# A change to a kernel

A Trainium2 kernel in Tile for eight cores. Each change is traced through the code before it is run; then its result is given, and at the end why.

## The reference

~~~python
import numpy as np
import jax
import jax.numpy as jnp
def _softmax(x, axis=-1):
    return jax.nn.softmax(x, axis=axis)
def _gelu(x):
    return jax.nn.gelu(x, approximate=True)
def _silu(x):
    return jax.nn.silu(x)
def _sigmoid(x):
    return jax.nn.sigmoid(x)
def _layernorm(x, axis=-1, eps=1e-05):
    m = jnp.mean(x, axis=axis, keepdims=True)
    v = jnp.var(x, axis=axis, keepdims=True)
    return (x - m) / jnp.sqrt(v + eps)
def _scatter_add(tgt, idx, src, axis=0):
    return tgt.at[idx].add(src)
def _segment_sum(src, seg, n):
    return jax.ops.segment_sum(src, seg, n)
kernel_name = 'mk_seq_postln_d1_jaxref_r8_eb6085'
def setup_float32(seed: int=0):
    np.random.seed(seed)
    _w = jnp.asarray
    def _L0_attn_setup():
        import jax, jax.numpy as jnp
        import numpy as np
        MAX_DIST = 8
        GUIDANCE_WEIGHT = 0.4
        EPS_MAG = 1e-06
        EPS_COS = 1e-08
        EPS_WSUM = 1e-08
        key = jax.random.key(0)
        k1, k2 = jax.random.split(key)
        embeddings = jax.random.normal(k1, (4, 256, 128), dtype=jnp.float32)
        guidance_trajectories = jax.random.normal(k2, (64, 128), dtype=jnp.float32)
        return {'embeddings': embeddings, 'guidance_trajectories': guidance_trajectories}
    _L0_attn_in = _L0_attn_setup()
    def _L0_ffn_setup():
        import jax, jax.numpy as jnp
        import numpy as np
        B, S, D, F, E = (4, 256, 128, 512, 8)
        LN_EPS = 1e-05
        key = jax.random.key(0)
        ks = jax.random.split(key, 6)
        sc = 0.02
        return {'x': jax.random.normal(ks[0], (B, S, D), dtype=jnp.float32), 'Wr': jax.random.normal(ks[1], (D, E), dtype=jnp.float32) * sc, 'br': jnp.zeros((E,), jnp.float32), 'ln_g': jnp.ones((D,), jnp.float32), 'ln_b': jnp.zeros((D,), jnp.float32), 'W1': jax.random.normal(ks[2], (E, D, F), dtype=jnp.float32) * sc, 'b1': jnp.zeros((E, F), jnp.float32), 'W2': jax.random.normal(ks[3], (E, F, D), dtype=jnp.float32) * sc, 'b2': jnp.zeros((E, D), jnp.float32)}
    _L0_ffn_in = _L0_ffn_setup()
    _d = {'L0_attn_embeddings': _L0_attn_in['embeddings'], 'L0_attn_guidance_trajectories': _L0_attn_in['guidance_trajectories'], 'L0_ffn_Wr': _L0_ffn_in['Wr'], 'L0_ffn_br': _L0_ffn_in['br'], 'L0_ffn_ln_g': _L0_ffn_in['ln_g'], 'L0_ffn_ln_b': _L0_ffn_in['ln_b'], 'L0_ffn_W1': _L0_ffn_in['W1'], 'L0_ffn_b1': _L0_ffn_in['b1'], 'L0_ffn_W2': _L0_ffn_in['W2'], 'L0_ffn_b2': _L0_ffn_in['b2']}
    _x0 = _d['L0_attn_embeddings']
    _d['L0_attn_embeddings'] = jax.random.normal(jax.random.fold_in(jax.random.key(0), 1), (16, 256, 128), dtype=_x0.dtype)
    del _x0
    return _d
def reference_float32(L0_attn_embeddings, L0_attn_guidance_trajectories, L0_ffn_Wr, L0_ffn_br, L0_ffn_ln_g, L0_ffn_ln_b, L0_ffn_W1, L0_ffn_b1, L0_ffn_W2, L0_ffn_b2):
    def _L0_attn_ref(embeddings, guidance_trajectories):
        import jax, jax.numpy as jnp
        import numpy as np
        MAX_DIST = 8
        GUIDANCE_WEIGHT = 0.4
        EPS_MAG = 1e-06
        EPS_COS = 1e-08
        EPS_WSUM = 1e-08
        B, S, D = embeddings.shape
        W = min(MAX_DIST, S - 1)
        diffs = embeddings[:, 1:, :] - embeddings[:, :-1, :]
        pos = jnp.arange(S)[:, None]
        k = jnp.arange(W)[None, :]
        idx = pos - W + k
        valid = (idx >= 0) & (pos >= 1)
        windows = diffs[:, jnp.clip(idx, 0, S - 2), :]
        w = jnp.minimum(pos, W)
        j = k - (W - w)
        lin = jnp.where(w > 1, 0.1 + 0.9 * j / jnp.maximum(w - 1, 1), 0.1)
        pos_weights = jnp.where(valid, lin, 0.0).astype(embeddings.dtype)
        mag = jnp.linalg.norm(windows, axis=-1, keepdims=True)
        is_valid_mag = mag > EPS_MAG
        normed = jnp.where(is_valid_mag, windows / jnp.where(is_valid_mag, mag, 1.0), 0.0)
        mag_weights = jnp.tanh(mag * 2.0)
        combined = pos_weights[None, :, :, None] * mag_weights
        g_norm = jnp.linalg.norm(guidance_trajectories, axis=-1)
        a_norm = jnp.linalg.norm(normed, axis=-1)
        dots = jnp.einsum('bswd,gd->bswg', normed, guidance_trajectories)
        sims = dots / (jnp.maximum(a_norm, EPS_COS)[..., None] * jnp.maximum(g_norm, EPS_COS))
        g_weights = jax.nn.softmax(sims * 2.0, axis=-1)
        influence = jnp.einsum('bswg,gd->bswd', g_weights, guidance_trajectories)
        blended = (1.0 - GUIDANCE_WEIGHT) * normed + GUIDANCE_WEIGHT * influence
        weight_sum = jnp.maximum(combined.sum(axis=2), EPS_WSUM)
        trajectories = (blended * combined).sum(axis=2) / weight_sum
        return trajectories
    def _L0_ffn_ref(x, Wr, br, ln_g, ln_b, W1, b1, W2, b2):
        import jax, jax.numpy as jnp
        import numpy as np
        B, S, D, F, E = (4, 256, 128, 512, 8)
        LN_EPS = 1e-05
        tokens_shape = x.shape[:-1]
        xt = x.reshape(-1, x.shape[-1])
        router_logits = xt @ Wr + br
        router_probs = jax.nn.softmax(router_logits, axis=-1)
        gates = jnp.max(router_probs, axis=-1, keepdims=True)
        idx = jnp.argmax(router_probs, axis=-1)
        onehot = jax.nn.one_hot(idx, E, dtype=xt.dtype)
        mu = jnp.mean(xt, axis=-1, keepdims=True)
        var = jnp.mean(jnp.square(xt - mu), axis=-1, keepdims=True)
        xn = (xt - mu) * jax.lax.rsqrt(var + LN_EPS) * ln_g + ln_b
        h = jnp.einsum('te,td,edf->tf', onehot, xn, W1) + b1[idx]
        h = jax.nn.relu(h)
        y = jnp.einsum('te,tf,efd->td', onehot, h, W2) + b2[idx]
        y = y * gates
        return y.reshape(tokens_shape + (y.shape[-1],))
    x = L0_attn_embeddings
    x = _layernorm(x + _L0_attn_ref(x, L0_attn_guidance_trajectories), axis=-1)
    x = _layernorm(x + _L0_ffn_ref(x, L0_ffn_Wr, L0_ffn_br, L0_ffn_ln_g, L0_ffn_ln_b, L0_ffn_W1, L0_ffn_b1, L0_ffn_W2, L0_ffn_b2), axis=-1)
    return x
_drawn_inputs = setup_float32
def setup_float32(seed=0):
    import zlib
    import numpy as np
    out = dict(_drawn_inputs(seed))
    spreads = {'L0_ffn_br': (0.0, 0.376),
     'L0_ffn_ln_g': (1.0, 0.6),
     'L0_ffn_ln_b': (0.0, 0.8),
     'L0_ffn_b1': (0.0, 0.8),
     'L0_ffn_b2': (0.0, 0.463)}
    factors = {'L0_ffn_Wr': 2.717, 'L0_ffn_W1': 4.831, 'L0_ffn_W2': 3.854}
    for name, (base, spread) in spreads.items():
        noise = np.random.default_rng([zlib.crc32(name.encode()), seed]).standard_normal(out[name].shape)
        drawn = base * np.exp(spread * noise) if base else spread * noise
        out[name] = jnp.asarray(drawn.astype(out[name].dtype))
    for name, factor in factors.items():
        out[name] = (out[name] * factor).astype(out[name].dtype)
    return out
def setup_inputs():
    return {k: jnp.asarray(v).astype(jnp.bfloat16) for k, v in setup_float32(0).items()}
def reference(**inputs):
    out = reference_float32(**{k: v.astype(jnp.float32) for k, v in inputs.items()})
    return jax.tree.map(lambda v: v.astype(jnp.bfloat16), out)
~~~

## The kernel

This version passes the check below.

~~~python
import numpy as np
import ml_dtypes
from concourse import mybir
import concourse.bass as bass
from concourse.libnrt import logical_to_physical_core_id, PhysicalAddress, get_dma_mask_from_physical
F32 = mybir.dt.float32
BF = mybir.dt.bfloat16
U32 = mybir.dt.uint32
ACT = mybir.ActivationFunctionType
ALU = mybir.AluOpType
AX = mybir.AxisListType
def input_shard_spec():
    return {"L0_attn_embeddings": (("core_a", "core_b", "hbm"), None, None)}
def _consts():
    bf = ml_dtypes.bfloat16
    eye = np.eye(128, dtype=np.float32)
    shift = np.zeros((128, 128), np.float32)
    for p in range(127):
        shift[p + 1, p] = 1.0
    at = np.zeros((256, 256), np.float32)
    rs = np.ones(256, np.float32)
    for s in range(1, 256):
        w = min(s, 8)
        rs[s] = 10.0 * (w - 1) if w > 1 else 10.0
        for k in range(w):
            at[s - w + k, s] = (w - 1) + 9 * k if w > 1 else 1.0
    a = at.reshape(128, 2, 128, 2).transpose(0, 1, 3, 2).reshape(128, 512)
    cb = np.concatenate([eye, -eye, shift, a], 1).astype(bf)
    cf = (1e-8 * rs.reshape(128, 2)).astype(np.float32)
    cf = np.concatenate([cf, np.tile(np.arange(8, dtype=np.float32), (128, 1))], 1)
    return cb, cf
def kernel(tc, ins, outs):
    nc = tc.nc
    x, g = ins["L0_attn_embeddings"], ins["L0_attn_guidance_trajectories"]
    out = outs[0]
    V, S, T, P = nc.vector, nc.scalar, nc.tensor, nc.gpsimd
    cb_np, cf_np = _consts()
    cb_d = nc.inline_tensor(cb_np, name="cb")
    cf_d = nc.inline_tensor(cf_np, name="cf")
    with (
        tc.sbuf_pool(name="k", bufs=1) as k,
        tc.sbuf_pool(name="w", bufs=2) as w,
        tc.psum_pool(name="pa", bufs=3) as pa,
        tc.psum_pool(name="ph", bufs=3) as ph,
        tc.psum_pool(name="py", bufs=2) as py,
    ):
        xt = k.tile([128, 2, 2, 128], BF, name="xt")
        nc.sync.dma_start(out=xt[:], in_=x.rearrange("b (p j) d -> p b j d", j=2))
        gsb = k.tile([64, 128], BF, name="gsb")
        nc.scalar.dma_start(out=gsb[:], in_=g[:, :])
        cb = k.tile([128, 896], BF, name="cb_sb")
        nc.scalar.dma_start(out=cb[:], in_=cb_d[:])
        cf = k.tile([128, 10], F32, name="cf_sb")
        nc.scalar.dma_start(out=cf[:], in_=cf_d[:])
        wr = k.tile([128, 8], BF, name="wr")
        nc.sync.dma_start(out=wr[:], in_=ins["L0_ffn_Wr"][:, :])
        brb = k.tile([128, 8], BF, name="brb")
        nc.scalar.dma_start(out=brb[:], in_=ins["L0_ffn_br"].rearrange("(o e) -> o e", o=1).broadcast_to([128, 8]))
        lg = k.tile([128, 2], BF, name="lg")
        nc.sync.dma_start(out=lg[:, 0:1], in_=ins["L0_ffn_ln_g"].rearrange("(p o) -> p o", o=1))
        nc.sync.dma_start(out=lg[:, 1:2], in_=ins["L0_ffn_ln_b"].rearrange("(p o) -> p o", o=1))
        b1 = k.tile([128, 8, 4], BF, name="b1")
        nc.sync.dma_start(out=b1[:], in_=ins["L0_ffn_b1"].rearrange("e (p c) -> p e c", c=4))
        b2 = k.tile([1, 8, 128], BF, name="b2")
        nc.sync.dma_start(out=b2[:], in_=ins["L0_ffn_b2"].rearrange("(o e) d -> o e d", o=1))
        w1 = k.tile([128, 8, 512], BF, name="w1")
        w2 = k.tile([128, 8, 4, 128], BF, name="w2")
        for q in range(2):
            nc.sync.dma_start(out=w1[:, 4 * q:4 * q + 4, :], in_=ins["L0_ffn_W1"][4 * q:4 * q + 4].rearrange("e d f -> d e f"))
            nc.sync.dma_start(out=w2[:, 4 * q:4 * q + 4], in_=ins["L0_ffn_W2"][4 * q:4 * q + 4].rearrange("e (p c) d -> p e c d", c=4))
        ident, nident, shift = cb[:, 0:128], cb[:, 128:256], cb[:, 256:384]
        at = cb[:, 384:896].rearrange("p (a j q) -> p a j q", a=2, j=2)
        epsr, iota8 = cf[:, 0:2], cf[:, 2:10]
        lgf = k.tile([128, 2], F32, name="lgf")
        V.tensor_copy(lgf[:], lg[:])
        b1f = k.tile([128, 8, 4], F32, name="b1f")
        V.tensor_copy(b1f[:], b1[:])
        brf = k.tile([128, 8], F32, name="brf")
        V.tensor_copy(brf[:], brb[:])
        mh = k.tile([128, 8], F32, name="mh")
        P.memset(mh[:], -0.5)
        ones = k.tile([128, 128], BF, name="ones")
        P.memset(ones[:], 1.0)
        every = k.tile([128, 2, 8, 256], BF, name="every")
        P.memset(every[:, :, 1:, :], 0.0)
        xTs = k.tile([128, 2, 2, 132], BF, name="xTs")
        P.memset(xTs[:, :, 0, 128:132], 0.0)
        junk = k.tile([128, 512], F32, name="junk")
        gss = k.tile([64, 2], F32, name="gss")
        S.activation(junk[0:64, 0:128], gsb[:], ACT.Square, accum_out=gss[:, 0:1])
        V.tensor_scalar(gss[:, 0:1], gss[:, 0:1], 1e-16, None, ALU.max)
        P.tensor_tensor(gss[:, 1:2], gss[:, 0:1], mh[0:64, 0:1], ALU.pow)
        gn = k.tile([64, 256], BF, name="gn")
        V.tensor_scalar(gn[:, 0:128], gsb[:], gss[:, 1:2], None, ALU.mult)
        ptg = pa.tile([128, 1024], BF, name="ptg", tag="A")
        T.transpose(ptg[:, 0:64], gn[:, 0:128], ident[0:64, 0:64])
        T.transpose(ptg[:, 64:128], gsb[:], ident[0:64, 0:64])
        gw = k.tile([128, 2, 72], BF, name="gw")
        gT = k.tile([128, 64], BF, name="gT")
        V.tensor_copy(gw[:, 0, 0:64], ptg[:, 0:64])
        V.tensor_copy(gw[:, 0, 64:72], wr[:])
        V.tensor_scalar(gw[:, 1, :], gw[:, 0, :], -1.0, None, ALU.mult)
        V.tensor_copy(gT[:], ptg[:, 64:128])
        psg = pa.tile([128, 512], F32, name="psg", tag="A")
        T.matmul(psg[0:64, 0:8], lhsT=gT[:], rhs=wr[:], start=True, stop=True)
        T.matmul(psg[:, 16:24], lhsT=ones[:], rhs=wr[:], start=True, stop=True)
        g4 = k.tile([64, 137], BF, name="g4")
        V.tensor_scalar(g4[:, 0:128], gsb[:], 0.4, None, ALU.mult)
        V.memset(g4[:, 128:129], 0.0)
        V.tensor_scalar(g4[:, 129:137], psg[0:64, 0:8], 0.4, None, ALU.mult)
        cw = k.tile([128, 8], F32, name="cw")
        V.tensor_scalar(cw[:], psg[:, 16:24], -1.0, None, ALU.mult)
        for h in range(2):
            pt = pa.tile([128, 1024], BF, name="pt", tag="A")
            for j in range(2):
                T.transpose(pt[:, 128 * j:128 * j + 128], xt[:, h, j, :], ident)
            V.tensor_copy(xTs[:, h, :, 0:128], pt[:, 0:256].rearrange("p (j q) -> p j q", j=2))
            pd = pa.tile([128, 512], F32, name="pd", tag="A")
            dif = pd[:, 0:256].rearrange("p (j d) -> p j d", j=2)
            for j in range(2):
                T.matmul(dif[:, j], lhsT=nident, rhs=xt[:, h, j, :], start=True, stop=False)
                T.matmul(dif[:, j], lhsT=(shift if j else ident), rhs=xt[:, h, 1 - j, :], start=False, stop=True)
            po = pa.tile([128, 512], F32, name="po", tag="A")
            dots = po[:, 0:144].rearrange("p (j c) -> p j c", j=2)
            for j in range(2):
                hi = xTs[:, h, 1, 0:128] if j == 0 else xTs[:, h, 0, 1:129]
                T.matmul(dots[:, j], lhsT=hi, rhs=gw[:, 0, :], start=True, stop=False)
                T.matmul(dots[:, j], lhsT=xTs[:, h, j, 0:128], rhs=gw[:, 1, :], start=False, stop=True)
            ss = w.tile([128, 2], F32, name="ss")
            for j in range(2):
                S.activation(junk[:, 0:128], dif[:, j], ACT.Square, accum_out=ss[:, j:j + 1])
            sc = w.tile([128, 2], F32, name="sc")
            V.tensor_scalar(sc[:], ss[:], 1e-19, None, ALU.max)
            iv = w.tile([128, 2], F32, name="iv")
            P.tensor_tensor(iv[:], sc[:], mh[:, 0:2], ALU.pow)
            mag = w.tile([128, 2], F32, name="mag")
            V.tensor_tensor(mag[:], ss[:], iv[:], ALU.mult)
            c = w.tile([128, 2], F32, name="c")
            S.activation(c[:], mag[:], ACT.Tanh, scale=2.0)
            inv = w.tile([128, 2], F32, name="inv")
            V.scalar_tensor_tensor(inv[:], ss[:], 1e-12, iv[:], ALU.is_gt, ALU.mult)
            cs = w.tile([128, 2], F32, name="cs")
            V.scalar_tensor_tensor(cs[:], c[:], 0.6, inv[:], ALU.mult, ALU.mult)
            cn = w.tile([128, 2, 137], BF, name="cn")
            for j in range(2):
                S.activation(cn[:, j, 0:128], dif[:, j], ACT.Copy, scale=cs[:, j:j + 1])
                V.tensor_scalar(cn[:, j, 129:137], dots[:, j, 64:72], cs[:, j:j + 1], None, ALU.mult)
            V.tensor_copy(cn[:, :, 128], c[:])
            nm = w.tile([128, 2], F32, name="nm")
            V.tensor_reduce(nm[:], dots[:, :, 0:64], AX.X, ALU.max, negate=True)
            i2 = w.tile([128, 2], F32, name="i2")
            V.tensor_scalar(i2[:], inv[:], 2.0, None, ALU.mult)
            bi = w.tile([128, 2], F32, name="bi")
            V.tensor_tensor(bi[:], nm[:], i2[:], ALU.mult)
            ex = w.tile([128, 2, 64], F32, name="ex")
            den = w.tile([128, 2], F32, name="den")
            for j in range(2):
                S.activation(ex[:, j], dots[:, j, 0:64], ACT.Exp, bias=bi[:, j:j + 1], scale=i2[:, j:j + 1], accum_out=den[:, j:j + 1])
            rd = w.tile([128, 2], F32, name="rd")
            V.reciprocal(rd[:], den[:])
            q = w.tile([128, 2], F32, name="q")
            V.tensor_tensor(q[:], rd[:], c[:], ALU.mult)
            Q = w.tile([128, 2, 64], BF, name="Q")
            for j in range(2):
                V.tensor_scalar(Q[:, j], ex[:, j], q[:, j:j + 1], None, ALU.mult)
            pn = pa.tile([128, 512], F32, name="pn", tag="A")
            num = pn[:, 0:274].rearrange("p (j c) -> p j c", j=2)
            xw = pn[:, 288:304].rearrange("p (j c) -> p j c", j=2)
            paq = pa.tile([128, 512], F32, name="paq", tag="A")
            for a in range(2):
                T.matmul(paq[0:64, 0:256], lhsT=Q[:, a], rhs=at[:, a].rearrange("p j q -> p (j q)"), start=(a == 0), stop=(a == 1))
            aq = w.tile([64, 2, 128], BF, name="aq")
            S.copy(aq[:], paq[0:64, 0:256].rearrange("p (j q) -> p j q", j=2))
            for j in range(2):
                T.matmul(xw[:, j], lhsT=xTs[:, h, j, 0:128], rhs=wr[:], start=True, stop=True, skip_group_check=True)
                T.matmul(num[:, j], lhsT=at[:, 0, j], rhs=cn[:, 0], start=True, stop=False, skip_group_check=True)
                T.matmul(num[:, j], lhsT=at[:, 1, j], rhs=cn[:, 1], start=False, stop=False, skip_group_check=True)
                T.matmul(num[:, j], lhsT=aq[:, j], rhs=g4[:], start=False, stop=True, skip_group_check=True)
            rw = w.tile([128, 2], F32, name="rw")
            V.tensor_tensor(rw[:], num[:, :, 128], epsr, ALU.max)
            V.reciprocal(rw[:], rw[:])
            z = w.tile([128, 2, 128], F32, name="z")
            zw = w.tile([128, 2, 8], F32, name="zw")
            st = w.tile([128, 2, 6], F32, name="st")
            mv = w.tile([128, 2, 2], F32, name="mv")
            for j in range(2):
                V.scalar_tensor_tensor(z[:, j], num[:, j, 0:128], rw[:, j:j + 1], xt[:, h, j, :], ALU.mult, ALU.add)
                V.bn_stats(st[:, j], z[:, j])
                V.bn_aggr(mv[:, j], st[:, j])
            xws = w.tile([128, 2, 8], F32, name="xws")
            V.tensor_copy(xws[:], xw)
            for j in range(2):
                V.scalar_tensor_tensor(zw[:, j], num[:, j, 129:137], rw[:, j:j + 1], xws[:, j], ALU.mult, ALU.add)
                V.scalar_tensor_tensor(zw[:, j], cw[:], mv[:, j, 0:1], zw[:, j], ALU.mult, ALU.add)
            vv = w.tile([128, 2, 2], F32, name="vv")
            V.tensor_scalar(vv[:, 0], mv[:, :, 1], 1e-5, None, ALU.add)
            V.tensor_scalar(vv[:, 1], mv[:, :, 1], 1.0 + 1e-5, 1e-10, ALU.mult, ALU.add)
            rr = w.tile([128, 2, 2], F32, name="rr")
            P.tensor_tensor(rr[:], vv[:], mh[:, 0:4].rearrange("p (a b) -> p a b", a=2), ALU.pow)
            x1 = w.tile([128, 2, 128], F32, name="x1")
            xn = w.tile([128, 2, 128], BF, name="xn")
            lo = w.tile([128, 2, 8], F32, name="lo")
            for j in range(2):
                V.tensor_scalar(xn[:, j], z[:, j], mv[:, j, 0:1], rr[:, 1, j:j + 1], ALU.subtract, ALU.mult)
                V.tensor_scalar(x1[:, j], z[:, j], mv[:, j, 0:1], rr[:, 0, j:j + 1], ALU.subtract, ALU.mult)
                V.scalar_tensor_tensor(lo[:, j], zw[:, j], rr[:, 0, j:j + 1], brf[:], ALU.mult, ALU.add)
            m8 = w.tile([128, 2, 8], F32, name="m8")
            x8 = w.tile([128, 2, 8], U32, name="x8")
            oh = w.tile([128, 2, 8], F32, name="oh")
            el = w.tile([128, 2, 8], F32, name="el")
            gd = w.tile([128, 2], F32, name="gd")
            ngm = w.tile([128, 2], F32, name="ngm")
            xi = w.tile([128, 2], F32, name="xi")
            for j in range(2):
                V.max(m8[:, j], lo[:, j])
                V.max_index(x8[:, j], m8[:, j], lo[:, j])
            V.tensor_copy(xi[:], x8[:, :, 0])
            V.tensor_scalar(ngm[:], m8[:, :, 0], -1.0, None, ALU.mult)
            for j in range(2):
                V.tensor_scalar(oh[:, j], iota8, xi[:, j:j + 1], None, ALU.is_equal)
                S.activation(el[:, j], lo[:, j], ACT.Exp, bias=ngm[:, j:j + 1], accum_out=gd[:, j:j + 1])
            gate = w.tile([128, 2], F32, name="gate")
            V.reciprocal(gate[:], gd[:])
            og = w.tile([128, 2, 8], F32, name="og")
            for j in range(2):
                V.tensor_scalar(og[:, j], oh[:, j], gate[:, j:j + 1], None, ALU.mult)
            pxn = pa.tile([128, 1024], BF, name="pxn", tag="A")
            for j in range(2):
                T.transpose(pxn[:, 128 * j:128 * j + 128], xn[:, j], ident)
            xnT = w.tile([128, 256], BF, name="xnT")
            V.tensor_scalar(xnT[:], pxn[:, 0:256], lgf[:, 0:1], lgf[:, 1:2], ALU.mult, ALU.add)
            for e in range(8):
                yp = py.tile([128, 512], F32, name="yp")
                y = yp[:, 0:256].rearrange("p (j d) -> p j d", j=2)
                hs = w.tile([128, 4, 256], BF, name="hs")
                for cc in range(2):
                    hp = ph.tile([128, 2, 256], F32, name="hp")
                    for c2 in range(2):
                        ch = 2 * cc + c2
                        T.matmul(hp[:, c2], lhsT=w1[:, e, ch::4], rhs=xnT[:], start=True, stop=True)
                        if c2 == 0:
                            S.activation(hs[:, ch], hp[:, c2], ACT.Relu, bias=b1f[:, e, ch:ch + 1])
                        else:
                            V.tensor_scalar(hs[:, ch], hp[:, c2], b1f[:, e, ch:ch + 1], 0.0, ALU.add, ALU.max)
                for j in range(2):
                    for ch in range(4):
                        T.matmul(y[:, j], lhsT=hs[:, ch, 128 * j:128 * j + 128], rhs=w2[:, e, ch, :], start=(ch == 0), stop=False, skip_group_check=True)
                    T.matmul(y[:, j], lhsT=ones[0:1, :], rhs=b2[:, e, :], start=False, stop=True, skip_group_check=True)
                for j in range(2):
                    V.scalar_tensor_tensor(x1[:, j], y[:, j], og[:, j, e:e + 1], x1[:, j], ALU.mult, ALU.add)
            st2 = w.tile([128, 2, 6], F32, name="st2")
            mv2 = w.tile([128, 2, 2], F32, name="mv2")
            for j in range(2):
                V.bn_stats(st2[:, j], x1[:, j])
                V.bn_aggr(mv2[:, j], st2[:, j])
            v3 = w.tile([128, 2], F32, name="v3")
            V.tensor_scalar(v3[:], mv2[:, :, 1], 1e-5, None, ALU.add)
            r3 = w.tile([128, 2], F32, name="r3")
            P.tensor_tensor(r3[:], v3[:], mh[:, 0:2], ALU.pow)
            for j in range(2):
                V.tensor_scalar(every[:, h, 0, 128 * j:128 * j + 128], x1[:, j], mv2[:, j, 0:1], r3[:, j:j + 1], ALU.subtract, ALU.mult)
        with tc.collective(replica_groups=[list(range(8))], shared_outs=[every[:]], sems=1) as cc:
            recv = cc.sems[0]
            for arm in tc.SwitchCoreId([mybir.EngineType.Pool], n=128):
                lgc = arm.logical
                r = lgc % 8
                tgt = logical_to_physical_core_id(lgc - r, 0, trn_type="TRN2")
                pa_ = PhysicalAddress.from_phys(tgt)
                if r:
                    mask = get_dma_mask_from_physical(arm.pa.phys, tgt)
                    for h in range(2):
                        cc.remote_dma(every[:, h, r, :], every[:, h, 0, :], remote_sem=recv, pid=pa_.pnc, routing_id=pa_.rid, dma_engine_mask=mask)
                else:
                    cc.wait_entry_barrier(synchronizes=[every[:]])
                    cc.wait_inc(recv, 2 * (16 * 3 + 8 * 4), acquire=[every[:]])
        ov = out.rearrange("(r b) (p j) d -> p b r (j d)", r=8, j=2)
        for h in range(2):
            nc.sync.dma_start(out=ov[:, h], in_=every[:, h])
~~~

## The check

Each version is built for the chip and then run in the instruction-level simulator with its race detector on. The run must end, and the outputs must be finite and agree with the reference within bounds. A version can fail by a data race, a semaphore race, a deadlock, NaN or inf, wrong values, a read of memory that it has not written, or a refusal by the build. The simulator fills memory that was never written with NaN and refuses most reads of bytes that still belong to an earlier tile. Tile gives a tile its slot at its first write; tiles of one tag take their slots in the order in which the code first writes them, while other ready work may be reordered; a deadlock over slots is found when the kernel is built.

## Change 1, to the kernel above

~~~diff
--- before.py
+++ after.py
@@ -25,10 +25,16 @@
         for k in range(w):
             at[s - w + k, s] = (w - 1) + 9 * k if w > 1 else 1.0
     a = at.reshape(128, 2, 128, 2).transpose(0, 1, 3, 2).reshape(128, 512)
-    cb = np.concatenate([eye, -eye, shift, a], 1).astype(bf)
+    e0 = np.zeros((128, 128), np.float32)
+    e0[0, 0] = 1.0
+    eye1 = eye - e0
+    cb = np.concatenate([eye, -eye, shift, eye1, e0, a], 1).astype(bf)
     cf = (1e-8 * rs.reshape(128, 2)).astype(np.float32)
-    cf = np.concatenate([cf, np.tile(np.arange(8, dtype=np.float32), (128, 1))], 1)
+    cf = np.concatenate([cf, np.arange(128, dtype=np.float32)[:, None], np.zeros((128, 1), np.float32)], 1)
     return cb, cf
+MASK_ON_EVAC = (0, 1, 2)
+ORDER = (0, 3, 4, 1, 5, 2, 6, 7)
+POOL_MASKED = (5, 6, 7)
 def kernel(tc, ins, outs):
     nc = tc.nc
     x, g = ins["L0_attn_embeddings"], ins["L0_attn_guidance_trajectories"]
@@ -40,114 +46,123 @@
     with (
         tc.sbuf_pool(name="k", bufs=1) as k,
         tc.sbuf_pool(name="w", bufs=2) as w,
-        tc.psum_pool(name="pa", bufs=3) as pa,
+        tc.sbuf_pool(name="hsp", bufs=4) as hsp,
+        tc.sbuf_pool(name="xmp", bufs=8) as xmp,
+        tc.psum_pool(name="pa", bufs=4) as pa,
         tc.psum_pool(name="ph", bufs=3) as ph,
-        tc.psum_pool(name="py", bufs=2) as py,
+        tc.psum_pool(name="py", bufs=1) as py,
     ):
         xt = k.tile([128, 2, 2, 128], BF, name="xt")
         nc.sync.dma_start(out=xt[:], in_=x.rearrange("b (p j) d -> p b j d", j=2))
         gsb = k.tile([64, 128], BF, name="gsb")
         nc.scalar.dma_start(out=gsb[:], in_=g[:, :])
-        cb = k.tile([128, 896], BF, name="cb_sb")
-        nc.scalar.dma_start(out=cb[:], in_=cb_d[:])
-        cf = k.tile([128, 10], F32, name="cf_sb")
-        nc.scalar.dma_start(out=cf[:], in_=cf_d[:])
+        cb = k.tile([128, 1152], BF, name="cb_sb")
+        nc.sync.dma_start(out=cb[:, 0:640], in_=cb_d[:, 0:640])
         wr = k.tile([128, 8], BF, name="wr")
         nc.sync.dma_start(out=wr[:], in_=ins["L0_ffn_Wr"][:, :])
-        brb = k.tile([128, 8], BF, name="brb")
-        nc.scalar.dma_start(out=brb[:], in_=ins["L0_ffn_br"].rearrange("(o e) -> o e", o=1).broadcast_to([128, 8]))
+        warm = k.tile([128, 2], F32, name="warm")
+        V.memset(warm[:], 0.0)
+        S.activation(warm[:, 1:2], warm[:, 0:1], ACT.Exp)
+        nc.sync.dma_start(out=cb[:, 640:1152], in_=cb_d[:, 640:1152])
         lg = k.tile([128, 2], BF, name="lg")
         nc.sync.dma_start(out=lg[:, 0:1], in_=ins["L0_ffn_ln_g"].rearrange("(p o) -> p o", o=1))
         nc.sync.dma_start(out=lg[:, 1:2], in_=ins["L0_ffn_ln_b"].rearrange("(p o) -> p o", o=1))
-        b1 = k.tile([128, 8, 4], BF, name="b1")
-        nc.sync.dma_start(out=b1[:], in_=ins["L0_ffn_b1"].rearrange("e (p c) -> p e c", c=4))
-        b2 = k.tile([1, 8, 128], BF, name="b2")
-        nc.sync.dma_start(out=b2[:], in_=ins["L0_ffn_b2"].rearrange("(o e) d -> o e d", o=1))
+        b1 = k.tile([1, 8, 512], BF, name="b1")
+        nc.sync.dma_start(out=b1[:], in_=ins["L0_ffn_b1"].rearrange("(o e) f -> o e f", o=1))
         w1 = k.tile([128, 8, 512], BF, name="w1")
         w2 = k.tile([128, 8, 4, 128], BF, name="w2")
         for q in range(2):
             nc.sync.dma_start(out=w1[:, 4 * q:4 * q + 4, :], in_=ins["L0_ffn_W1"][4 * q:4 * q + 4].rearrange("e d f -> d e f"))
+        cf = k.tile([128, 4], F32, name="cf_sb")
+        nc.sync.dma_start(out=cf[:], in_=cf_d[:])
+        brb = k.tile([128, 8], BF, name="brb")
+        nc.sync.dma_start(out=brb[:], in_=ins["L0_ffn_br"].rearrange("(o e) -> o e", o=1).broadcast_to([128, 8]))
+        b2 = k.tile([8, 128], BF, name="b2")
+        nc.sync.dma_start(out=b2[:], in_=ins["L0_ffn_b2"][:, :])
+        for q in range(2):
             nc.sync.dma_start(out=w2[:, 4 * q:4 * q + 4], in_=ins["L0_ffn_W2"][4 * q:4 * q + 4].rearrange("e (p c) d -> p e c d", c=4))
-        ident, nident, shift = cb[:, 0:128], cb[:, 128:256], cb[:, 256:384]
-        at = cb[:, 384:896].rearrange("p (a j q) -> p a j q", a=2, j=2)
-        epsr, iota8 = cf[:, 0:2], cf[:, 2:10]
-        lgf = k.tile([128, 2], F32, name="lgf")
-        V.tensor_copy(lgf[:], lg[:])
-        b1f = k.tile([128, 8, 4], F32, name="b1f")
-        V.tensor_copy(b1f[:], b1[:])
-        brf = k.tile([128, 8], F32, name="brf")
-        V.tensor_copy(brf[:], brb[:])
+        ident, nident, shift, eye1, e0 = (cb[:, 128 * i:128 * i + 128] for i in range(5))
+        at = cb[:, 640:1152].rearrange("p (a j q) -> p a j q", a=2, j=2)
+        epsr, iotap = cf[:, 0:2], cf[:, 2:3]
         mh = k.tile([128, 8], F32, name="mh")
         P.memset(mh[:], -0.5)
+        xTs = k.tile([128, 2, 2, 132], BF, name="xTs")
+        P.memset(xTs[:, :, 0, 128:132], 0.0)
+        xn = k.tile([128, 2, 2, 128], BF, name="xn")
+        P.memset(xn[:, :, :, 0], 1.0)
         ones = k.tile([128, 128], BF, name="ones")
         P.memset(ones[:], 1.0)
-        every = k.tile([128, 2, 8, 256], BF, name="every")
-        P.memset(every[:, :, 1:, :], 0.0)
-        xTs = k.tile([128, 2, 2, 132], BF, name="xTs")
-        P.memset(xTs[:, :, 0, 128:132], 0.0)
         junk = k.tile([128, 512], F32, name="junk")
         gss = k.tile([64, 2], F32, name="gss")
         S.activation(junk[0:64, 0:128], gsb[:], ACT.Square, accum_out=gss[:, 0:1])
         V.tensor_scalar(gss[:, 0:1], gss[:, 0:1], 1e-16, None, ALU.max)
         P.tensor_tensor(gss[:, 1:2], gss[:, 0:1], mh[0:64, 0:1], ALU.pow)
-        gn = k.tile([64, 256], BF, name="gn")
-        V.tensor_scalar(gn[:, 0:128], gsb[:], gss[:, 1:2], None, ALU.mult)
-        ptg = pa.tile([128, 1024], BF, name="ptg", tag="A")
-        T.transpose(ptg[:, 0:64], gn[:, 0:128], ident[0:64, 0:64])
-        T.transpose(ptg[:, 64:128], gsb[:], ident[0:64, 0:64])
+        every = k.tile([128, 2, 8, 256], BF, name="every")
+        gn = k.tile([64, 128], BF, name="gn")
         gw = k.tile([128, 2, 72], BF, name="gw")
         gT = k.tile([128, 64], BF, name="gT")
-        V.tensor_copy(gw[:, 0, 0:64], ptg[:, 0:64])
-        V.tensor_copy(gw[:, 0, 64:72], wr[:])
-        V.tensor_scalar(gw[:, 1, :], gw[:, 0, :], -1.0, None, ALU.mult)
-        V.tensor_copy(gT[:], ptg[:, 64:128])
-        psg = pa.tile([128, 512], F32, name="psg", tag="A")
-        T.matmul(psg[0:64, 0:8], lhsT=gT[:], rhs=wr[:], start=True, stop=True)
-        T.matmul(psg[:, 16:24], lhsT=ones[:], rhs=wr[:], start=True, stop=True)
         g4 = k.tile([64, 137], BF, name="g4")
-        V.tensor_scalar(g4[:, 0:128], gsb[:], 0.4, None, ALU.mult)
-        V.memset(g4[:, 128:129], 0.0)
-        V.tensor_scalar(g4[:, 129:137], psg[0:64, 0:8], 0.4, None, ALU.mult)
         cw = k.tile([128, 8], F32, name="cw")
-        V.tensor_scalar(cw[:], psg[:, 16:24], -1.0, None, ALU.mult)
-        for h in range(2):
+        xws = k.tile([128, 2, 2, 8], F32, name="xws")
+        brf = k.tile([128, 8], F32, name="brf")
+        D = [dict() for _ in range(2)]
+        def front(h):
+            d = D[h]
+            d["pd"] = pd = pa.tile([128, 512], F32, name="pd", tag="A")
+            d["dif"] = dif = pd[:, 0:256].rearrange("p (j d) -> p j d", j=2)
+            for j in range(2):
+                T.matmul(dif[:, j], lhsT=nident, rhs=xt[:, h, j, :], start=True, stop=False, skip_group_check=True)
+                T.matmul(dif[:, j], lhsT=(shift if j else ident), rhs=xt[:, h, 1 - j, :], start=False, stop=True, skip_group_check=True)
+            ss = w.tile([128, 2], F32, name="ss")
+            S.activation(junk[:, 0:128], dif[:, 0], ACT.Square, accum_out=ss[:, 0:1])
+            S.activation(junk[:, 128:256], dif[:, 1], ACT.Square, accum_out=ss[:, 1:2])
+            sc = w.tile([128, 2], F32, name="sc")
+            V.tensor_scalar(sc[:], ss[:], 1e-19, None, ALU.max)
+            d["iv"] = iv = w.tile([128, 2], F32, name="iv")
+            P.tensor_tensor(iv[:], sc[:], mh[:, 0:2], ALU.pow)
+            d["ss"] = ss
             pt = pa.tile([128, 1024], BF, name="pt", tag="A")
             for j in range(2):
                 T.transpose(pt[:, 128 * j:128 * j + 128], xt[:, h, j, :], ident)
             V.tensor_copy(xTs[:, h, :, 0:128], pt[:, 0:256].rearrange("p (j q) -> p j q", j=2))
-            pd = pa.tile([128, 512], F32, name="pd", tag="A")
-            dif = pd[:, 0:256].rearrange("p (j d) -> p j d", j=2)
-            for j in range(2):
-                T.matmul(dif[:, j], lhsT=nident, rhs=xt[:, h, j, :], start=True, stop=False)
-                T.matmul(dif[:, j], lhsT=(shift if j else ident), rhs=xt[:, h, 1 - j, :], start=False, stop=True)
-            po = pa.tile([128, 512], F32, name="po", tag="A")
-            dots = po[:, 0:144].rearrange("p (j c) -> p j c", j=2)
+        def gprep():
+            V.tensor_scalar(gn[:], gsb[:], gss[:, 1:2], None, ALU.mult)
+            ptg = pa.tile([128, 1024], BF, name="ptg", tag="A")
+            T.transpose(ptg[:, 0:64], gn[:], ident[0:64, 0:64])
+            T.transpose(ptg[:, 64:128], gsb[:], ident[0:64, 0:64])
+            V.tensor_copy(gw[:, 0, 0:64], ptg[:, 0:64])
+            V.tensor_copy(gw[:, 0, 64:72], wr[:])
+            V.tensor_scalar(gw[:, 1, :], gw[:, 0, :], -1.0, None, ALU.mult)
+            S.copy(gT[:], ptg[:, 64:128])
+        def gprep2():
+            psg = pa.tile([128, 512], F32, name="psg", tag="A")
+            T.matmul(psg[0:64, 0:8], lhsT=gT[:], rhs=wr[:], start=True, stop=True, skip_group_check=True)
+            T.matmul(psg[:, 16:24], lhsT=ones[:], rhs=wr[:], start=True, stop=True, skip_group_check=True)
+            for b in range(2):
+                for j in range(2):
+                    T.matmul(psg[:, 32 + 16 * b + 8 * j:40 + 16 * b + 8 * j], lhsT=xTs[:, b, j, 0:128], rhs=wr[:], start=True, stop=True, skip_group_check=True)
+            P.tensor_scalar(g4[:, 0:128], gsb[:], 0.4, None, ALU.mult)
+            P.memset(g4[:, 128:129], 0.0)
+            V.tensor_scalar(g4[:, 129:137], psg[0:64, 0:8], 0.4, None, ALU.mult)
+            V.tensor_scalar(cw[:], psg[:, 16:24], -1.0, None, ALU.mult)
+            S.copy(xws[:].rearrange("p b j e -> p (b j e)"), psg[:, 32:64])
+            P.tensor_copy(brf[:], brb[:])
+        def attn(h):
+            d = D[h]
+            dif, pd, ss, iv = d["dif"], d["pd"], d["ss"], d["iv"]
+            dots = pd[:, 256:400].rearrange("p (j c) -> p j c", j=2)
             for j in range(2):
                 hi = xTs[:, h, 1, 0:128] if j == 0 else xTs[:, h, 0, 1:129]
-                T.matmul(dots[:, j], lhsT=hi, rhs=gw[:, 0, :], start=True, stop=False)
-                T.matmul(dots[:, j], lhsT=xTs[:, h, j, 0:128], rhs=gw[:, 1, :], start=False, stop=True)
-            ss = w.tile([128, 2], F32, name="ss")
-            for j in range(2):
-                S.activation(junk[:, 0:128], dif[:, j], ACT.Square, accum_out=ss[:, j:j + 1])
-            sc = w.tile([128, 2], F32, name="sc")
-            V.tensor_scalar(sc[:], ss[:], 1e-19, None, ALU.max)
-            iv = w.tile([128, 2], F32, name="iv")
-            P.tensor_tensor(iv[:], sc[:], mh[:, 0:2], ALU.pow)
+                T.matmul(dots[:, j], lhsT=hi, rhs=gw[:, 0, :], start=True, stop=False, skip_group_check=True)
+                T.matmul(dots[:, j], lhsT=xTs[:, h, j, 0:128], rhs=gw[:, 1, :], start=False, stop=True, skip_group_check=True)
+            nm = w.tile([128, 2], F32, name="nm")
+            V.tensor_reduce(nm[:], dots[:, :, 0:64], AX.X, ALU.max, negate=True)
             mag = w.tile([128, 2], F32, name="mag")
             V.tensor_tensor(mag[:], ss[:], iv[:], ALU.mult)
+            inv = w.tile([128, 2], F32, name="inv")
+            V.scalar_tensor_tensor(inv[:], ss[:], 1e-12, iv[:], ALU.is_gt, ALU.mult)
             c = w.tile([128, 2], F32, name="c")
             S.activation(c[:], mag[:], ACT.Tanh, scale=2.0)
-            inv = w.tile([128, 2], F32, name="inv")
-            V.scalar_tensor_tensor(inv[:], ss[:], 1e-12, iv[:], ALU.is_gt, ALU.mult)
-            cs = w.tile([128, 2], F32, name="cs")
-            V.scalar_tensor_tensor(cs[:], c[:], 0.6, inv[:], ALU.mult, ALU.mult)
-            cn = w.tile([128, 2, 137], BF, name="cn")
-            for j in range(2):
-                S.activation(cn[:, j, 0:128], dif[:, j], ACT.Copy, scale=cs[:, j:j + 1])
-                V.tensor_scalar(cn[:, j, 129:137], dots[:, j, 64:72], cs[:, j:j + 1], None, ALU.mult)
-            V.tensor_copy(cn[:, :, 128], c[:])
-            nm = w.tile([128, 2], F32, name="nm")
-            V.tensor_reduce(nm[:], dots[:, :, 0:64], AX.X, ALU.max, negate=True)
             i2 = w.tile([128, 2], F32, name="i2")
             V.tensor_scalar(i2[:], inv[:], 2.0, None, ALU.mult)
             bi = w.tile([128, 2], F32, name="bi")
@@ -156,6 +171,9 @@
             den = w.tile([128, 2], F32, name="den")
             for j in range(2):
                 S.activation(ex[:, j], dots[:, j, 0:64], ACT.Exp, bias=bi[:, j:j + 1], scale=i2[:, j:j + 1], accum_out=den[:, j:j + 1])
+            cs = w.tile([128, 2], F32, name="cs")
+            V.scalar_tensor_tensor(cs[:], c[:], 0.6, inv[:], ALU.mult, ALU.mult)
+            cn = w.tile([128, 2, 137], BF, name="cn")
             rd = w.tile([128, 2], F32, name="rd")
             V.reciprocal(rd[:], den[:])
             q = w.tile([128, 2], F32, name="q")
@@ -163,18 +181,22 @@
             Q = w.tile([128, 2, 64], BF, name="Q")
             for j in range(2):
                 V.tensor_scalar(Q[:, j], ex[:, j], q[:, j:j + 1], None, ALU.mult)
+            V.tensor_scalar(cn[:, 0, 0:128], dif[:, 0], cs[:, 0:1], None, ALU.mult)
+            S.activation(cn[:, 1, 0:128], dif[:, 1], ACT.Copy, scale=cs[:, 1:2])
+            for j in range(2):
+                V.tensor_scalar(cn[:, j, 129:137], dots[:, j, 64:72], cs[:, j:j + 1], None, ALU.mult)
+            P.tensor_copy(cn[:, :, 128], c[:])
             pn = pa.tile([128, 512], F32, name="pn", tag="A")
             num = pn[:, 0:274].rearrange("p (j c) -> p j c", j=2)
-            xw = pn[:, 288:304].rearrange("p (j c) -> p j c", j=2)
             paq = pa.tile([128, 512], F32, name="paq", tag="A")
             for a in range(2):
                 T.matmul(paq[0:64, 0:256], lhsT=Q[:, a], rhs=at[:, a].rearrange("p j q -> p (j q)"), start=(a == 0), stop=(a == 1))
             aq = w.tile([64, 2, 128], BF, name="aq")
             S.copy(aq[:], paq[0:64, 0:256].rearrange("p (j q) -> p j q", j=2))
             for j in range(2):
-                T.matmul(xw[:, j], lhsT=xTs[:, h, j, 0:128], rhs=wr[:], start=True, stop=True, skip_group_check=True)
                 T.matmul(num[:, j], lhsT=at[:, 0, j], rhs=cn[:, 0], start=True, stop=False, skip_group_check=True)
                 T.matmul(num[:, j], lhsT=at[:, 1, j], rhs=cn[:, 1], start=False, stop=False, skip_group_check=True)
+            for j in range(2):
                 T.matmul(num[:, j], lhsT=aq[:, j], rhs=g4[:], start=False, stop=True, skip_group_check=True)
             rw = w.tile([128, 2], F32, name="rw")
             V.tensor_tensor(rw[:], num[:, :, 128], epsr, ALU.max)
@@ -185,94 +207,149 @@
             mv = w.tile([128, 2, 2], F32, name="mv")
             for j in range(2):
                 V.scalar_tensor_tensor(z[:, j], num[:, j, 0:128], rw[:, j:j + 1], xt[:, h, j, :], ALU.mult, ALU.add)
+            for j in range(2):
                 V.bn_stats(st[:, j], z[:, j])
+            for j in range(2):
                 V.bn_aggr(mv[:, j], st[:, j])
-            xws = w.tile([128, 2, 8], F32, name="xws")
-            V.tensor_copy(xws[:], xw)
-            for j in range(2):
-                V.scalar_tensor_tensor(zw[:, j], num[:, j, 129:137], rw[:, j:j + 1], xws[:, j], ALU.mult, ALU.add)
-                V.scalar_tensor_tensor(zw[:, j], cw[:], mv[:, j, 0:1], zw[:, j], ALU.mult, ALU.add)
             vv = w.tile([128, 2, 2], F32, name="vv")
             V.tensor_scalar(vv[:, 0], mv[:, :, 1], 1e-5, None, ALU.add)
             V.tensor_scalar(vv[:, 1], mv[:, :, 1], 1.0 + 1e-5, 1e-10, ALU.mult, ALU.add)
             rr = w.tile([128, 2, 2], F32, name="rr")
             P.tensor_tensor(rr[:], vv[:], mh[:, 0:4].rearrange("p (a b) -> p a b", a=2), ALU.pow)
-            x1 = w.tile([128, 2, 128], F32, name="x1")
-            xn = w.tile([128, 2, 128], BF, name="xn")
+            for j in range(2):
+                V.scalar_tensor_tensor(zw[:, j], num[:, j, 129:137], rw[:, j:j + 1], xws[:, h, j], ALU.mult, ALU.add)
+                V.scalar_tensor_tensor(zw[:, j], cw[:], mv[:, j, 0:1], zw[:, j], ALU.mult, ALU.add)
             lo = w.tile([128, 2, 8], F32, name="lo")
             for j in range(2):
-                V.tensor_scalar(xn[:, j], z[:, j], mv[:, j, 0:1], rr[:, 1, j:j + 1], ALU.subtract, ALU.mult)
-                V.tensor_scalar(x1[:, j], z[:, j], mv[:, j, 0:1], rr[:, 0, j:j + 1], ALU.subtract, ALU.mult)
                 V.scalar_tensor_tensor(lo[:, j], zw[:, j], rr[:, 0, j:j + 1], brf[:], ALU.mult, ALU.add)
             m8 = w.tile([128, 2, 8], F32, name="m8")
             x8 = w.tile([128, 2, 8], U32, name="x8")
-            oh = w.tile([128, 2, 8], F32, name="oh")
+            for j in range(2):
+                V.max(m8[:, j], lo[:, j])
+            for j in range(2):
+                V.max_index(x8[:, j], m8[:, j], lo[:, j])
+            xi = w.tile([128, 2], BF, name="xi")
+            V.tensor_copy(xi[:], x8[:, :, 0])
+            nb = w.tile([128, 2], F32, name="nb")
+            V.scalar_tensor_tensor(nb[:], mv[:, :, 0], -1.0, rr[:, 1], ALU.mult, ALU.mult)
+            for j in range(2):
+                S.activation(xn[:, h, j, 1:128], z[:, j, 1:128], ACT.Identity, scale=rr[:, 1, j:j + 1], bias=nb[:, j:j + 1])
+            pxn = pa.tile([128, 1024], BF, name="pxn", tag="A")
+            for j in range(2):
+                T.transpose(pxn[:, 128 * j:128 * j + 128], xn[:, h, j], ident)
+            d["xnT"] = xnT = w.tile([128, 256], BF, name="xnT")
+            S.copy(xnT[:], pxn[:, 0:256])
+            pmi = pa.tile([128, 512], F32, name="pmi", tag="A")
+            for j in range(2):
+                T.matmul(pmi[:, 128 * j:128 * j + 128], lhsT=xi[:, j:j + 1].broadcast_to([128, 128]), rhs=ident, start=True, stop=True, skip_group_check=True)
+            d["mis"] = mis = w.tile([128, 256], BF, name="mis")
+            S.copy(mis[:], pmi[:, 0:256])
+            d["ohT"] = ohT = w.tile([8, 256], BF, name="ohT")
+            V.tensor_scalar(ohT[:], mis[0:8, :], iotap[0:8], None, ALU.is_equal)
+            d["x1"] = x1 = w.tile([128, 2, 128], F32, name="x1")
+            for j in range(2):
+                P.tensor_scalar(x1[:, j], z[:, j], mv[:, j, 0:1], rr[:, 0, j:j + 1], ALU.subtract, ALU.mult)
+            ngm = w.tile([128, 2], F32, name="ngm")
+            P.tensor_scalar(ngm[:], m8[:, :, 0], -1.0, None, ALU.mult)
             el = w.tile([128, 2, 8], F32, name="el")
             gd = w.tile([128, 2], F32, name="gd")
-            ngm = w.tile([128, 2], F32, name="ngm")
-            xi = w.tile([128, 2], F32, name="xi")
-            for j in range(2):
-                V.max(m8[:, j], lo[:, j])
-                V.max_index(x8[:, j], m8[:, j], lo[:, j])
-            V.tensor_copy(xi[:], x8[:, :, 0])
-            V.tensor_scalar(ngm[:], m8[:, :, 0], -1.0, None, ALU.mult)
-            for j in range(2):
-                V.tensor_scalar(oh[:, j], iota8, xi[:, j:j + 1], None, ALU.is_equal)
+            for j in range(2):
                 S.activation(el[:, j], lo[:, j], ACT.Exp, bias=ngm[:, j:j + 1], accum_out=gd[:, j:j + 1])
-            gate = w.tile([128, 2], F32, name="gate")
+            d["gate"] = gate = w.tile([128, 2], F32, name="gate")
             V.reciprocal(gate[:], gd[:])
-            og = w.tile([128, 2, 8], F32, name="og")
-            for j in range(2):
-                V.tensor_scalar(og[:, j], oh[:, j], gate[:, j:j + 1], None, ALU.mult)
-            pxn = pa.tile([128, 1024], BF, name="pxn", tag="A")
-            for j in range(2):
-                T.transpose(pxn[:, 128 * j:128 * j + 128], xn[:, j], ident)
-            xnT = w.tile([128, 256], BF, name="xnT")
-            V.tensor_scalar(xnT[:], pxn[:, 0:256], lgf[:, 0:1], lgf[:, 1:2], ALU.mult, ALU.add)
-            for e in range(8):
-                yp = py.tile([128, 512], F32, name="yp")
-                y = yp[:, 0:256].rearrange("p (j d) -> p j d", j=2)
-                hs = w.tile([128, 4, 256], BF, name="hs")
-                for cc in range(2):
-                    hp = ph.tile([128, 2, 256], F32, name="hp")
+        mm = k.tile([128, 128], BF, name="mm")
+        wp = k.tile([128, 8, 512], BF, name="wp")
+        def wprep():
+            lgf = k.tile([128, 2], F32, name="lgf")
+            P.tensor_copy(lgf[:], lg[:])
+            P.tensor_scalar(mm[:], eye1, lgf[:, 0:1], None, ALU.mult)
+            P.tensor_scalar(mm[0:1, :], ones[0:1, :], lgf[0:1, 0:1], -1.0, ALU.mult, ALU.mult)
+            P.tensor_copy(mm[:, 0:1], lg[:, 1:2])
+            for i, e in enumerate(ORDER):
+                pw = ph.tile([128, 512], F32, name="pw", tag="H")
+                T.matmul(pw[:], lhsT=mm[:], rhs=w1[:, e, :], start=True, stop=False)
+                T.matmul(pw[:], lhsT=e0[0:1, :], rhs=b1[:, e, :], start=False, stop=True)
+                if i % 2:
+                    S.copy(wp[:, e, :], pw[:])
+                else:
+                    V.tensor_copy(wp[:, e, :], pw[:])
+        yb = py.tile([128, 4, 128], F32, name="yb")
+        def ffn(h):
+            d = D[h]
+            xnT, mis, ohT = d["xnT"], d["mis"], d["ohT"]
+            y = yb[:, 2 * h:2 * h + 2]
+            for j in range(2):
+                T.matmul(y[:, j], lhsT=ohT[:, 128 * j:128 * j + 128], rhs=b2[:], start=True, stop=False, skip_group_check=True)
+            msk = {}
+            for e in ORDER:
+                m = xmp.tile([128, 256], BF, name="m")
+                msk[e] = m
+                if e in MASK_ON_EVAC:
+                    V.tensor_scalar(m[:], mis[:], float(e), None, ALU.is_equal)
+                elif e in POOL_MASKED:
+                    P.tensor_scalar(m[:], mis[:], float(e), None, ALU.is_equal)
+                    P.tensor_tensor(m[:], m[:], xnT[:], ALU.mult)
+                else:
+                    V.scalar_tensor_tensor(m[:], mis[:], float(e), xnT[:], ALU.is_equal, ALU.mult)
+            for e in ORDER:
+                m = msk[e]
+                ev = e in MASK_ON_EVAC
+                src = xnT if ev else m
+                hs = hsp.tile([128, 4, 256], BF, name="hs")
+                for u in range(2):
+                    hp = ph.tile([128, 2, 256], F32, name="hp", tag="H")
                     for c2 in range(2):
-                        ch = 2 * cc + c2
-                        T.matmul(hp[:, c2], lhsT=w1[:, e, ch::4], rhs=xnT[:], start=True, stop=True)
-                        if c2 == 0:
-                            S.activation(hs[:, ch], hp[:, c2], ACT.Relu, bias=b1f[:, e, ch:ch + 1])
-                        else:
-                            V.tensor_scalar(hs[:, ch], hp[:, c2], b1f[:, e, ch:ch + 1], 0.0, ALU.add, ALU.max)
+                        T.matmul(hp[:, c2], lhsT=wp[:, e, 2 * u + c2::4], rhs=src[:], start=True, stop=True, skip_group_check=True)
+                    if ev:
+                        V.scalar_tensor_tensor(hs[:, 2 * u:2 * u + 2], hp[:], 0.0, m[:].rearrange("p (o t) -> p o t", o=1).broadcast_to([128, 2, 256]), ALU.max, ALU.mult)
+                    else:
+                        S.activation(hs[:, 2 * u:2 * u + 2], hp[:], ACT.Relu)
+                last = e == ORDER[-1]
                 for j in range(2):
                     for ch in range(4):
-                        T.matmul(y[:, j], lhsT=hs[:, ch, 128 * j:128 * j + 128], rhs=w2[:, e, ch, :], start=(ch == 0), stop=False, skip_group_check=True)
-                    T.matmul(y[:, j], lhsT=ones[0:1, :], rhs=b2[:, e, :], start=False, stop=True, skip_group_check=True)
-                for j in range(2):
-                    V.scalar_tensor_tensor(x1[:, j], y[:, j], og[:, j, e:e + 1], x1[:, j], ALU.mult, ALU.add)
+                        T.matmul(y[:, j], lhsT=hs[:, ch, 128 * j:128 * j + 128], rhs=w2[:, e, ch, :], start=False, stop=(last and ch == 3), skip_group_check=True)
+            x2 = w.tile([128, 2, 128], F32, name="x2")
             st2 = w.tile([128, 2, 6], F32, name="st2")
             mv2 = w.tile([128, 2, 2], F32, name="mv2")
             for j in range(2):
-                V.bn_stats(st2[:, j], x1[:, j])
+                V.scalar_tensor_tensor(x2[:, j], y[:, j], d["gate"][:, j:j + 1], d["x1"][:, j], ALU.mult, ALU.add)
+            for j in range(2):
+                V.bn_stats(st2[:, j], x2[:, j])
+            for j in range(2):
                 V.bn_aggr(mv2[:, j], st2[:, j])
             v3 = w.tile([128, 2], F32, name="v3")
             V.tensor_scalar(v3[:], mv2[:, :, 1], 1e-5, None, ALU.add)
             r3 = w.tile([128, 2], F32, name="r3")
             P.tensor_tensor(r3[:], v3[:], mh[:, 0:2], ALU.pow)
-            for j in range(2):
-                V.tensor_scalar(every[:, h, 0, 128 * j:128 * j + 128], x1[:, j], mv2[:, j, 0:1], r3[:, j:j + 1], ALU.subtract, ALU.mult)
-        with tc.collective(replica_groups=[list(range(8))], shared_outs=[every[:]], sems=1) as cc:
-            recv = cc.sems[0]
-            for arm in tc.SwitchCoreId([mybir.EngineType.Pool], n=128):
-                lgc = arm.logical
-                r = lgc % 8
-                tgt = logical_to_physical_core_id(lgc - r, 0, trn_type="TRN2")
-                pa_ = PhysicalAddress.from_phys(tgt)
-                if r:
-                    mask = get_dma_mask_from_physical(arm.pa.phys, tgt)
-                    for h in range(2):
+            nb3 = w.tile([128, 2], F32, name="nb3")
+            V.scalar_tensor_tensor(nb3[:], mv2[:, :, 0], -1.0, r3[:], ALU.mult, ALU.mult)
+            V.tensor_scalar(every[:, h, 0, 0:128], x2[:, 0], mv2[:, 0, 0:1], r3[:, 0:1], ALU.subtract, ALU.mult)
+            S.activation(every[:, h, 0, 128:256], x2[:, 1], ACT.Identity, scale=r3[:, 1:2], bias=nb3[:, 1:2])
+        ov = out.rearrange("(r b) (p j) d -> p b r (j d)", r=8, j=2)
+        def send(h):
+            with tc.collective(replica_groups=[list(range(8))], shared_outs=[every[:, h]], sems=1, alternate_barrier_sems=bool(h)) as cc:
+                recv = cc.sems[0]
+                for arm in tc.SwitchCoreId([mybir.EngineType.Pool], n=128):
+                    lgc = arm.logical
+                    r = lgc % 8
+                    tgt = logical_to_physical_core_id(lgc - r, 0, trn_type="TRN2")
+                    pa_ = PhysicalAddress.from_phys(tgt)
+                    if r:
+                        mask = get_dma_mask_from_physical(arm.pa.phys, tgt)
                         cc.remote_dma(every[:, h, r, :], every[:, h, 0, :], remote_sem=recv, pid=pa_.pnc, routing_id=pa_.rid, dma_engine_mask=mask)
-                else:
-                    cc.wait_entry_barrier(synchronizes=[every[:]])
-                    cc.wait_inc(recv, 2 * (16 * 3 + 8 * 4), acquire=[every[:]])
-        ov = out.rearrange("(r b) (p j) d -> p b r (j d)", r=8, j=2)
-        for h in range(2):
+                    else:
+                        cc.wait_entry_barrier(synchronizes=[every[:, h]])
+                        cc.wait_inc(recv, 16 * 3 + 8 * 4, acquire=[every[:, h]])
             nc.sync.dma_start(out=ov[:, h], in_=every[:, h])
+        front(0)
+        gprep()
+        front(1)
+        gprep2()
+        attn(0)
+        P.memset(every[:, :, 1:, :], 0.0)
+        wprep()
+        attn(1)
+        ffn(0)
+        ffn(1)
+        send(0)
+        send(1)
~~~

### Trace

1. The hunks in order.
   - Constants: `cb` grows to 1152 columns (adds `eye1`, `e0`); `cf` becomes 4 columns (eps, partition number, zero).
   - Pools: `hsp` 4, `xmp` 8, `pa` 4, `ph` 3, `py` 1.
   - Loads: split and reordered; `b1` becomes `[1, 8, 512]`, `b2` becomes `[8, 128]`; a `warm` activation is added.
   - `front`/`gprep`/`gprep2`: `dif` and `dots` share bank `pd`; the router products move into `psg` and `xws`.
   - `attn`: the `num` loop is split in two, `xw` goes, `pmi`/`mis`/`ohT` are new.
   - `wprep`: LayerNorm gain, bias and `b1` are folded into `wp`.
   - `ffn`: both halves accumulate all experts in the one bank `yb`.
   - `send`: one collective per half, each waiting for 80.

2. PSUM space. `pa` 4 + `ph` 3 (`pw` and `hp` share tag `H`, 2 KiB each) + `py` 1 = 8 banks, which is all there are. SBUF growth is `wp` 8 KiB, `b1` 8 KiB, `hsp` 8 KiB and `xmp` 4 KiB per partition; the total stays far below the limit.

3. Can the slots of tag `A` block? First writes run `pd0, pt0, ptg, pd1, pt1, psg, paq0, pn0, pxn0, pmi0`. `pd0` and `pd1` live into `attn`, leaving two slots for the rest. `pt0` and `ptg` end with their copies, and `paq0` with `pn0` fit in two. If `pt1` had to take `pd0`'s slot, the last reads of `pd0` are the `cn` evacuations; these need `gw`, `xTs[:, 0]` and `cs`, none of which comes from `pt1` or `psg`. No cycle appears.

4. Who writes `cn`, `xn` and `mm` before they are read? `cn` columns 0:128 come from V (j=0) and S (j=1), 128 from P, 129:137 from V. `xn` column 0 comes from `P.memset(xn[:, :, :, 0], 1.0)` and columns 1:128 from the Identity activations. `mm` is filled whole by `eye1` times gain, then row 0 is set to minus gain 0, then column 0 to the LayerNorm bias. All covered.

5. Is the fold right? Output row i of `pw` is g_i·w1_i − g_0·w1_0 for i ≥ 1, and row 0 is Σ b_k·w1_k plus `b1` through `e0[0:1, :]`. With channel 0 of `xn` equal to 1, and normalised channel 0 equal to minus the sum of the others, the product equals the reference up to rounding. The algebra closes.

6. Operand legality. The new P instructions read `mis`, `m`, `z`, `m8`, `gsb`, `brb`, `c` and `lg`, all in SBUF; the PSUM reads are on V and S. `hs` for experts 0..2 takes one PSUM input (`hp`) and one SBUF input (`m`). `pmi` uses `xi` broadcast as stationary, giving `xi[n]` in every row; indices 0..7 are exact in BF. `ohT` compares rows 0..7 with `iotap[0:8]`. Nothing here is refused by the printed rules.

7. `dif` and `dots` in `pd`. `dots` starts with `start=True` after both `dif` groups have ended. The Trainium skill's page "PSUM — Partial Sum Buffer" says that such a matmul clears written-bits over the whole 2 KiB bank on the quadrants it writes, and leaves the data. `dif` is only read afterwards, so its values stand. Within `dots`, j=0 ends before j=1 starts. This sharing is harmless.

8. The split `num` loop. The first loop has `T.matmul(num[:, j], lhsT=at[:, 0, j], rhs=cn[:, 0], start=True, stop=False, ...)` and then `at[:, 1, j]` with `start=False`; a second loop has `lhsT=aq[:, j], rhs=g4[:], start=False, stop=True`. `num[:, 0]` holds columns 0..136 and `num[:, 1]` columns 137..273, both in bank `pn` on all four quadrants. By hand:
   - j=0: start clears the bank's bits, writes columns 0..136 and sets their bits; the second matmul adds.
   - j=1: start clears the bits of all 512 columns, including 0..136, then sets 137..273; the second adds.
   - `aq` j=0, `start=False`: the bits of 0..136 are clear, so the matmul overwrites.
   - `aq` j=1: the bits of 137..273 are set, so it adds correctly.

   In the earlier code all three matmuls of j=0 ended before j=1 started, so the order of groups has changed.

9. Could scheduling put `aq` j=0 ahead of the j=1 start? `aq` j=0 writes the same columns as the second j=0 matmul, so it follows it, and that one already needs `cn[:, 1]`. The j=1 start needs only `cn[:, 0]` and `at`, is written earlier in the code, and is ready no later. The printed order therefore holds. `skip_group_check=True` takes away the group check named by that flag, so the open group is not shown to be refused.

10. Effect in values. For j=0, `num[:, 0, 128]` receives column 128 of `g4`, which is `P.memset(g4[:, 128:129], 0.0)`: the weight sum becomes 0. `rw` is then the reciprocal of `epsr`, between 1e8/70 and about 1e8, finite. `z[:, 0]` becomes the influence times a number in the millions plus `xt`, with the `cn` part lost. The LayerNorm scales this back to order one but in a wrong direction, and `lo` routes by it. Every even token is wrong, with no NaN.

11. `yb` shows the same pattern. `y[:, 0]` then `y[:, 1]` are both opened by `lhsT=ohT[...], rhs=b2[:], start=True`; every expert matmul is `start=False`. The j=1 start clears the j=0 bits, so the first expert matmul, of expert 0, overwrites `y[:, 0]` and `b2` is lost for j=0. `ffn(1)` opens in the same bank, after `ffn(0)` in the code.

12. `psg` and `pmi` hold only single matmuls with start and stop, so clearing costs nothing there. `pw` is a lone group in its bank.

13. `send`. Each of the two collectives waits for 16·3 + 8·4 = 80, half of the earlier 160, for one transfer per sender. The memset of slots 1.. precedes both in code and `shared_outs` names the half. The second sets `alternate_barrier_sems`; how the builder uses that is left out. No fault follows from the printed lines.

14. Weighing. Steps 8 to 10 are certain on every schedule, and step 11 adds a second certain loss of `b2`. Both leave finite numbers and no unordered access, so no race or NaN is expected to come first. The forecast is finite wrong values, chiefly on even tokens.

Verdict before the run: it gives wrong values (chance of passing: 8 in 100).

### Result

The version gave wrong values.

~~~text
AssertionError: relative error 9.457045e-01 > 2e-2
assert 0.9457045021848853 < 0.02
~~~

## Trying a fix

Steps 8 and 11 found this fault: relative error 0.9457045021848853 against 0.02 fits the overwritten `num[:, 0]`, and `yb` repeats the slip. Each shared bank needs one clearing start, on its first matmul; this keeps the split loop and the single `yb` bank.

~~~diff
--- before.py
+++ after.py
@@ -195,5 +195,5 @@
             S.copy(aq[:], paq[0:64, 0:256].rearrange("p (j q) -> p j q", j=2))
             for j in range(2):
-                T.matmul(num[:, j], lhsT=at[:, 0, j], rhs=cn[:, 0], start=True, stop=False, skip_group_check=True)
+                T.matmul(num[:, j], lhsT=at[:, 0, j], rhs=cn[:, 0], start=(j == 0), stop=False, skip_group_check=True)
                 T.matmul(num[:, j], lhsT=at[:, 1, j], rhs=cn[:, 1], start=False, stop=False, skip_group_check=True)
             for j in range(2):
@@ -280,5 +280,5 @@
             y = yb[:, 2 * h:2 * h + 2]
             for j in range(2):
-                T.matmul(y[:, j], lhsT=ohT[:, 128 * j:128 * j + 128], rhs=b2[:], start=True, stop=False, skip_group_check=True)
+                T.matmul(y[:, j], lhsT=ohT[:, 128 * j:128 * j + 128], rhs=b2[:], start=(h == 0 and j == 0), stop=False, skip_group_check=True)
             msk = {}
             for e in ORDER:
~~~

The first start clears all bits of its bank. Other column ranges then overwrite on their first matmul and add afterwards, so no partial sum is lost. The new dependence is that this start is queued first, as it stands in the code. Space and counts stay the same. A hidden error in the folded weights or the two collectives remains possible, but the algebra of step 5 closes. Chance of passing: 88 in 100.

The patched version passed the check.

The run confirms both edits together; neither was tested alone, and the patched version was not run on a chip. It cures the fault and gives up nothing: the split loop and single bank `yb` stay, with no wait added. "Each shared bank needs one clearing start" is too wide: `pd` and `psg` take several starts harmlessly, since no group there is open when another starts. The code shows no other place to mend.

## Why change 1 failed

By the Trainium skill's page "PSUM — Partial Sum Buffer", a start clears the written-bits of the whole 2 KiB bank on the quadrants written, so an open group there overwrites its sum. Before the change each j closed its group in `num` before the next start in the code, and so did each j in `y`, which took the `b2` term in the same group. By the page's measurements a chip would give wrong numbers too, with no error raised.

The trace in hindsight. The forecast was right. Step 8 decided it, by running the clear and set of the bits through both loops, and step 10 carried it to finite values. Step 9's "The printed order therefore holds" does not follow from its reasons: the second matmul of j=0 needs `cn[:, 1]` and the j=1 start does not, so those reasons leave room for the start to be queued between the two matmuls of j=0. The second would then overwrite the first and `aq` would add, so a part of the sum is lost in either order. Step 10's range for `rw` holds: `rs` is 1 at position 0, which is an even one, and 10 to 70 elsewhere, so `rw` is 1e8 there and between 1e8/70 and 1e7 at the others. Its "Every even token is wrong" is one position per sequence too wide for the `num` fault: the column of `at` for position 0 is zero, so `aq` and `num` are 0 there and `z` is `xt`, as in the reference; only the lost `b2` of step 11 spoils that token. Step 13 rested on a left-out builder rule; the patched version keeps both `send` calls unchanged and passed, which settles that doubt for the check.

To carry over. Where a change interleaves accumulation groups that share a PSUM bank and quadrants, or adds more groups to one bank, run the written-bits through every `start=True` in issue order; `skip_group_check=True` leaves that to the author.
